# A change to a kernel

A Trainium2 kernel in raw Bass. Each change is traced through the code before it is run; then its result is given, and at the end why.

## The inputs

From the reference program:

~~~python
kernel_name = 'mk_adaln_d1_jaxref_r4_08cac4'
~~~

The reference program's inputs, by name, type and shape:

~~~text
L0_attn_X: float32 [2, 2048, 512]
L0_attn_S_n: float32 [2, 512]
L0_attn_W_Q: float32 [512, 512]
L0_attn_hh_b: float32 [512]
L0_attn_gn_weight: float32 [512]
L0_attn_gn_bias: float32 [512]
L0_ffn_lut: float32 [16]
L0_ffn_gate_idx: int32 [1376, 512]
L0_ffn_up_idx: int32 [1376, 512]
L0_ffn_down_idx: int32 [512, 1376]
L0_c: float32 [2, 512]
L0_wmod: float32 [512, 3072]
~~~

## The kernel

This version passes the check below. Parts that the changes do not touch are left out, as marked.

~~~python
from contextlib import ExitStack, contextmanager
import numpy as np
import concourse.bass as bass
from concourse import mybir
F32 = mybir.dt.float32
F16 = mybir.dt.float16
I32 = mybir.dt.int32
ALU = mybir.AluOpType
ACT = mybir.ActivationFunctionType
AX = mybir.AxisListType.X
RMAX = bass.bass_isa.ReduceOp.max
P = 128
BATCH, T, C = 2, 2048, 512
BLK = 512
A = BLK // P
K = C // P
NB = T // BLK
F = 1376
J = -(-F // P)
F_LAST = F - (J - 1) * P
GRP, GSZ = 32, 16
ROPE = 64
S = 2
G = BATCH * NB // S
LUT = 16
EPS = 1e-5
# ... lines 27 to 32 stand in the diff
        self.eng, self.sem, self.base, self.n = eng, sem, 0, 0
    def step(self, ins):
        ins.then_inc(self.sem, 1)
        self.n += 1
        self.eng.wait_ge(self.sem, self.base + self.n)
    @contextmanager
    def loop(self, first, end, per):
        start = self.base + self.n
        with self.eng.Fori(first, end) as i:
            self.base, self.n = start + (i - first) * per, 0
            yield i
            assert self.n == per, self.n
        self.base, self.n = start + (end - first) * per, 0
def reach(eng, sem, value):
    if not isinstance(value, int) or value > 0:
        eng.wait_ge(sem, value)
def build(nc, x, wq, hh_b, gn_w, gn_b, lut, idx, c_t, wmod, cos, sin, out):
    x2_dram = nc.dram_tensor("x2_dram", (BATCH, NB, P, A * C), F32, kind="Internal").ap()
    x_rows = x.rearrange("b (m p q) n -> b m p q n", p=P, q=A)
    x_toks = x.rearrange("b (m a p) n -> b m p a n", p=P, a=A)
    x2_rows = x2_dram.rearrange("b m p (q n) -> b m p q n", q=A)
    out_rows = out.rearrange("b (m p q) n -> b m p q n", p=P, q=A)
    with ExitStack() as ctx:
        def sb(name, shape, dt):
            return ctx.enter_context(nc.sbuf_tensor(name, shape, dt))
        def sem(name):
# ... lines 59 to 65 stand in the diff
        H = work[:, 0:A * C].rearrange("p (a n) -> p a n", a=A)
        hq_all = work[:, A * C:2 * A * C].bitcast(F16)
        hq = [hq_all[:, h * K * BLK:(h + 1) * K * BLK].rearrange("p (k n) -> p k n", k=K) for h in range(2)]
        R = [sb(f"R{i}", [P, A * C], F32) for i in range(2)]
        xa = sb("xa", [P, A, C], F32)
        h32 = sb("h32", [P, 2, BLK], F32)
        sq = sb("sq", [P, 2, BLK], F32)
        WQ = [sb(f"WQ{h}", [P, K, C], F16) for h in range(2)]
# ... lines 74 to 79 left out
        ident = sb("ident", [P, P], F32)
# ... lines 81 to 86 left out
        st = sb("st", [P, A, 6], F32)
        mv = sb("mv", [P, A, 2], F32)
        ls = sb("ls", [P, 5, A], F32)
        gs = sb("gs", [P, 4, A * GRP], F32)
        col = sb("col", [P, 16], F32)
        hd = sb("hd", [P, S, BLK], F32)
# ... lines 93 to 103 stand in the diff
        wq_in = sem("wq_in"); const_in = sem("const_in"); rope_in = sem("rope_in")
        mod_in = [sem(f"mod_in{s}") for s in range(6)]
# ... lines 106 to 112 stand in the diff
        ln_stats = sem("ln_stats"); xn_ready = sem("xn_ready"); xt_ready = sem("xt_ready")
        h32_ready = sem("h32_ready"); hi_ready = sem("hi_ready"); lo_ready = sem("lo_ready")
# ... lines 115 to 121 stand in the diff
        block = ctx.enter_context(nc.Block())
        LN_A = [0, 1, 2, 3, 8, 9, 10, 11]
        LN_B = [4, 5, 6, 7, 12, 13, 14, 15]
        R_A = [0, 1, 2, 3, 6, 7, 8, 9]
# ... lines 126 to 135 stand in the diff
            def x2_of_block(b, q):
                return x2_dram.rearrange("b m p (q n) -> b q p m n", q=A)[b, q]
            sp.dma_start(cT[:], c_t).then_inc(const_in, 16)
            sp.dma_start(lutS[:], lut.partition_broadcast(P)).then_inc(const_in, 16)
            sp.dma_start(hhS[:], hh_b.partition_broadcast(P)).then_inc(const_in, 16)
            sp.dma_start(gnw[:], gn_w).then_inc(const_in, 16)
            sp.dma_start(gnb[:], gn_b).then_inc(const_in, 16)
            load_x(x_toks[0, 0], 0)
            wq_f32 = hid[0][:, 0:2 * K * C].bitcast(F32).rearrange("p (k n) -> p k n", k=K)
# ... lines 145 to 218 stand in the diff
            pool.wait_ge(id_zero, 1)
            nc.gpsimd.affine_select(out=ident[:], in_=ident[:], compare_op=ALU.not_equal, fill=1.0, base=0,
# ... lines 221 to 232 stand in the diff
                for k in range(K):
                    act.wait_ge(xt_ready, K * m + k + 1)
                    reach(act, lo_ready, K * m + max(k - 1, 0))
# ... lines 236 to 242 left out
            def tanh(n, a):
                act.wait_ge(pre_tanh, A * n + a + 1)
                nc.scalar.activation(H[:, a], H[:, a], ACT.Tanh, scale=c_isq).then_inc(tanh_ready, 1)
            def square(n, a):
                act.wait_ge(centered, A * n + a + 1)
                reach(act, sq_summed, A * n + max(a - 1, 0))
                nc.scalar.activation(sq[:, a % 2], H[:, a], ACT.Square).then_inc(squared, 1)
            def silu(g, j, s):
                u = (g * J + j) * S + s
                act.wait_ge(gu_ready, u + 1)
                reach(act, hd_ready, u - 1 if g or s else u)
                nc.scalar.activation(sg[:, s], bank(GU[2 * s]), ACT.Silu, scale=c_is).then_inc(silu_ready, 1)
            def hid_hi(g, j, s):
                u = (g * J + j) * S + s
# ... lines 257 to 316 stand in the diff
            steps = Steps(dve, dstep)
            step = steps.step
# ... lines 319 to 321 left out
            def rsqrt(x_, t_, y_):
                step(v.tensor_scalar(t_.bitcast(I32), x_.bitcast(I32), 1, None, ALU.logical_shift_right))
                step(v.tensor_scalar(y_.bitcast(I32), t_.bitcast(I32), -1.0, RSQRT_SEED, ALU.mult, ALU.add))
                for _ in range(3):
# ... lines 326 to 335 stand in the diff
                    ins = v.bn_aggr(mv[:, a], st[:, a])
                step(ins)
                reach(dve, xn_ready, m)
                step(v.tensor_scalar(ls[:, 0], mv[:, :, 1], EPS, None, ALU.add))
# ... lines 340 to 349 stand in the diff
                Q = bank(QY[a % 2])
                half = ROPE // 2
                at = (q * A + a) * half
# ... lines 353 to 378 left out
            def group_scale(n, b):
                dve.wait_ge(sq_summed, A * n + A)
                step(v.tensor_scalar(gs[:, 1], gs[:, 1], 1.0 / GSZ, EPS, ALU.mult, ALU.add))
                rsqrt(gs[:, 1], gs[:, 2], gs[:, 3])
                r = gs[:, 3].rearrange("p (a g) -> p a g", a=A)
                ga = vec[:, GA, :, b].unsqueeze(2).broadcast_to((P, A, GRP))
                step(v.tensor_tensor(r, r, ga, ALU.mult))
# ... lines 386 to 397 stand in the diff
                    v.scalar_tensor_tensor(Rk, bank(TB[k % 2]), gnw[:, k:k + 1], Rk, ALU.mult, ALU.add) \
                     .then_inc(x2_ready, 1)
            def group_norm(n, q):
# ... lines 401 to 427 stand in the diff
                dve.wait_ge(silu_ready, u + 1)
                v.scalar_tensor_tensor(hd[:, s], bank(GU[2 * s + 1]), c_kappa, sg[:, s], ALU.mult, ALU.mult) \
                 .then_inc(hd_ready, 1)
            def hid_lo(g, j, s):
                u = (g * J + j) * S + s
                dve.wait_ge(hid_hi_ready, u + 1)
                at = bass.ds((j * S + s) * BLK, BLK)
                v.tensor_tensor(hid[1][:, at], hd[:, s], hid[0][:, at], ALU.subtract).then_inc(hid_ready, 1)
# ... lines 436 to 492 left out
                .then_inc(vec_ready, 1)
            for b in range(BATCH):
# ... lines 495 to 574 stand in the diff
                        reach(pe, h32_ready, K * m)
                        reach(pe, x2_ready, K * a_blocks)
                    else:
# ... lines 578 to 584 stand in the diff
                reach(pe, o_ready, y_before)
                for a in range(A):
                    reach(pe, q_taken, A * n + max(a - 1, 0))
                    for k in range(K):
                        for i, (wp, hp) in enumerate(SPLIT):
                            ins = nc.tensor.matmul(bank(QY[a % 2]), hq[hp][:, k, a * P:(a + 1) * P], WQ[wp][:, k],
                                                   start=(k == 0 and i == 0), stop=(k == K - 1 and i == 2))
                    ins.then_inc(q_ready, 1)
            def transpose_g(n, m):
                pe.wait_ge(g_ready, n + 1)
                pe.wait_ge(h32_ready, K * (m + 1))
                for k in range(K):
                    if k >= 2:
                        pe.wait_ge(x2_ready, K * n + k - 1)
                    for a in range(A):
                        ins = nc.tensor.transpose(bank(TB[k % 2])[:, a * P:(a + 1) * P],
                                                  H[:, a, k * P:(k + 1) * P], ident[:])
                    ins.then_inc(gt_ready, 1)
            def gate_up(g, j, s):
                u = (g * J + j) * S + s
                reach(pe, hd_ready, u - 1 if g or s else u)
                for t in range(2):
                    for k in range(K):
                        for i, (wp, hp) in enumerate(SPLIT):
                            at = (2 * j + t) * BLK + k * P
                            ins = nc.tensor.matmul(bank(GU[2 * s + t]), W[wp][:, bass.ds(at, P)], h2[hp][:, s, k],
                                                   start=(k == 0 and i == 0), stop=(k == K - 1 and i == 2))
                ins.then_inc(gu_ready, 1)
            def down(g, s, q, par):
# ... lines 614 to 621 left out
                ins.then_inc(y_ready, 1)
            def mod_vec(sections, slot):
                for s in sections:
                    pe.wait_ge(mod_in[s], 16)
# ... lines 626 to 632 stand in the diff
                pe.wait_ge(mod_in[s], 16)
# ... lines 634 to 698 stand in the diff
    angle = np.arange(T, dtype=np.float32)[:, None] * inv_freq[None, :]
    lay = lambda a: np.ascontiguousarray(
# ... lines 701 to 718 left out
~~~

## The check

Each version is built for the chip and then run in the instruction-level simulator with its race detector on. The run must end, and the outputs must be finite and agree with the reference within bounds. A version can fail by a data race, a semaphore race, a deadlock, NaN or inf, wrong values, a read of memory that it has not written, or a refusal by the build. The simulator fills memory that was never written with NaN and refuses most reads of bytes that still belong to an earlier tile.

## Change 1, to the kernel above

~~~diff
--- before.py
+++ after.py
@@ -27,6 +27,8 @@
 RSQRT_SEED = float(0x5F3759DF)
 EXP1 = float(1 << 23)
 SA, CA, GA, SB, CB, GB = range(6)
+NCH = 3 * J
+AHEAD = 4
 SPLIT = ((0, 0), (0, 1), (1, 0))
 class Steps:
     def __init__(self, eng, sem):
@@ -59,7 +61,9 @@
             return ctx.enter_context(nc.semaphore(name))
         w_all = sb("w_all", [P, 2 * 3 * J * BLK], F16)
         W = [w_all[:, h * 3 * J * BLK:(h + 1) * 3 * J * BLK] for h in range(2)]
-        mod_w = w_all[:, 0:2 * 6 * K * C].bitcast(F32).rearrange("p (s k n) -> p s k n", s=6, k=K)
+        MOD_AT = (0, 8, 16, 24, NCH + 16, NCH + 24)
+        mod_w = [w_all[:, at * BLK:at * BLK + 2 * K * C].bitcast(F32).rearrange("p (k n) -> p k n", k=K)
+                 for at in MOD_AT]
         hid = [sb(f"hid{h}", [P, J * S * BLK], F16) for h in range(2)]
         h2 = [sb(f"h2_{h}", [P, S, K, BLK], F16) for h in range(2)]
         work = sb("work", [P, 2 * A * C], F32)
@@ -93,11 +97,21 @@
         ps = ctx.enter_context(nc.psum_tensor("ps", [P, 8 * BLK], F32))
         def bank(i):
             return ps[:, i * BLK:(i + 1) * BLK]
-        GU, TB, QY, MASK = (0, 1, 2, 3), (4, 5), (6, 7), (4, 5, 6)
-        idxb = [h32[:, i, :].bitcast(I32) for i in range(2)]
-        bit = [sq[:, i, :].bitcast(I32) for i in range(2)]
-        pairs = [work[:, :].rearrange("p (g n) -> p g n", n=BLK)[:, g, :] for g in range(8)], \
-                [R[g // 4][:, g % 4 * BLK:(g % 4 + 1) * BLK] for g in range(8)]
+        GU, TB, QY = (0, 1, 2, 3), (4, 5), (6, 7)
+        h2_flat = [h.rearrange("p s k n -> p (s k n)").bitcast(F32) for h in h2]
+        def part(t, i):
+            return t[:, i * BLK:(i + 1) * BLK]
+        class Scratch:
+            def __init__(self, idx, bit, mask, pairs):
+                self.idx, self.bit = [i.bitcast(I32) for i in idx], [b.bitcast(I32) for b in bit]
+                self.mask, self.pairs = [m.bitcast(I32) for m in mask], pairs
+        in_attn = Scratch([part(h2_flat[0], i) for i in (0, 1)], [part(h2_flat[0], i) for i in (2, 3)],
+                          [part(h2_flat[1], i) for i in (0, 1, 2)],
+                          [[part(hid[i][:, :].bitcast(F32), g) for g in range(8)] for i in range(2)])
+        in_ffn = Scratch([h32[:, i] for i in range(2)], [sq[:, i] for i in range(2)], [xa[:, i] for i in range(3)],
+                         [[part(work, g) for g in range(8)], [part(R[g // 4], g % 4) for g in range(8)]])
+        def scratch(early):
+            return in_attn if early else in_ffn
         (c_wqmax, c_wqall, c_sq, c_isq, c_s, c_is, c_sh, c_kappa, c_kappa2, c_e, c_tmp) = \
             (col[:, i:i + 1] for i in range(11))
         x_in = sem("x_in"); rows_in = [sem("rows_in0"), sem("rows_in1")]
@@ -106,7 +120,7 @@
         idx_in = [sem("idx_in0"), sem("idx_in1")]
         x2_out = sem("x2_out"); y_out = sem("y_out")
         id_zero = sem("id_zero"); id_ready = sem("id_ready"); wq_all = sem("wq_all")
-        dstep = sem("dstep"); astep = sem("astep")
+        dstep = sem("dstep")
         silu_c = sem("silu_c"); vec_mm = sem("vec_mm"); row_mm = sem("row_mm")
         vec_ready = sem("vec_ready"); row_ready = sem("row_ready")
         wq_max = sem("wq_max"); wq_ready = sem("wq_ready"); scales_ready = sem("scales_ready")
@@ -115,7 +129,7 @@
         q_ready = sem("q_ready"); q_taken = sem("q_taken"); pre_tanh = sem("pre_tanh"); tanh_ready = sem("tanh_ready")
         centered = sem("centered"); squared = sem("squared"); sq_summed = sem("sq_summed")
         g_ready = sem("g_ready"); gt_ready = sem("gt_ready"); x2_ready = sem("x2_ready")
-        bit_ready = sem("bit_ready"); pairs_ready = sem("pairs_ready"); w_built = sem("w_built")
+        idx_used = sem("idx_used"); bit_ready = sem("bit_ready"); w_hi = sem("w_hi"); pairs_ready = sem("pairs_ready"); w_built = sem("w_built")
         gu_ready = sem("gu_ready"); silu_ready = sem("silu_ready"); hd_ready = sem("hd_ready")
         hid_hi_ready = sem("hid_hi_ready"); hid_ready = sem("hid_ready")
         y_ready = sem("y_ready"); o_ready = sem("o_ready")
@@ -126,10 +140,14 @@
         R_D = [4, 5, 10, 11, 12, 13, 14, 15]
         @block.sync
         def _(sp):
-            def load_x(src, m):
-                reach(sp, xt_ready, 4 * m)
-                sp.dma_start(xa[:], src).then_inc(x_in, 16)
-            def load_rows(r, src, count):
+            def load_x(src, m, tile=xa):
+                reach(sp, xt_ready, K * m if tile is xa else 0)
+                sp.dma_start(tile[:], src).then_inc(x_in, 16)
+            def load_idx(w, par, early):
+                reach(sp, idx_used, w - 1)
+                sp.dma_start(scratch(early).idx[par], idx[w] if isinstance(w, int) else
+                             idx[bass.ds(w, 1)].squeeze(0)).then_inc(idx_in[par], 16)
+            def load_rows(r, src):
                 sp.dma_start(R[r].rearrange("p (q n) -> p q n", q=A), src).then_inc(rows_in[r], 16)
             def rows_of_block(b, q):
                 return x.rearrange("b (m p q) n -> b q p m n", p=P, q=A)[b, q]
@@ -145,74 +163,85 @@
             sp.dma_start(wq_f32, wq.rearrange("(k p) n -> p k n", p=P)).then_inc(wq_in, 16)
             mod_v = wmod.rearrange("(k p) (s n) -> s p k n", p=P, s=6)
             for s in (SA, CA, GA):
-                sp.dma_start(mod_w[:, s], mod_v[s]).then_inc(mod_in[s], 16)
+                sp.dma_start(mod_w[s], mod_v[s]).then_inc(mod_in[s], 16)
             sp.dma_start(cosT[:], cos).then_inc(rope_in, 16)
             sp.dma_start(sinT[:], sin).then_inc(rope_in, 16)
-            load_rows(0, rows_of_block(0, 0), 0)
+            load_rows(0, rows_of_block(0, 0))
             for s in (SB, CB, GB):
-                sp.dma_start(mod_w[:, s], mod_v[s]).then_inc(mod_in[s], 16)
+                sp.dma_start(mod_w[s], mod_v[s]).then_inc(mod_in[s], 16)
+            load_idx(0, 0, True)
+            load_idx(1, 1, True)
             for q in range(NB):
-                n = q
                 if q + 1 < NB:
-                    load_x(x_toks[0, q + 1], LN_A[n] + 1)
-                    reach(sp, x2_out, 16 * n)
-                    load_rows((n + 1) % 2, rows_of_block(0, q + 1), 0)
-                sp.wait_ge(x2_ready, K * (n + 1))
-                if n:
-                    sp.wait_ge(x2_out, 16 * n)
-                sp.dma_start(x2_of_block(0, q), R[n % 2].rearrange("p (q n) -> p q n", q=A)).then_inc(x2_out, 16)
+                    load_x(x_toks[0, q + 1], q + 1)
+                    reach(sp, x2_out, 16 * q)
+                    load_rows((q + 1) % 2, rows_of_block(0, q + 1))
+                for i in range(2, AHEAD + 2):
+                    if i == AHEAD + 1:
+                        sp.wait_ge(x2_ready, K * (q + 1))
+                        sp.dma_start(x2_of_block(0, q), R[q % 2].rearrange("p (q n) -> p q n", q=A)) \
+                          .then_inc(x2_out, 16)
+                    w = AHEAD * q + i
+                    if w < AHEAD * NB:
+                        load_idx(w, w % 2, True)
             sp.wait_ge(x2_out, 16 * NB)
-            for s in range(S + 1):
-                load_x(x2_rows[0, s], LN_B[s])
-            for w in range(2):
-                if w == 0:
-                    sp.wait_ge(lo_ready, K * (LN_B[S - 1] + 1))
-                sp.dma_start(idxb[w], idx[w]).then_inc(idx_in[w], 16)
-            with sp.Fori(1, (3 * J + 1) // 2) as i:
-                for w in range(2):
-                    sp.wait_ge(w_built, 2 * i + w - 1)
-                    sp.dma_start(idxb[w], idx[bass.ds(2 * i + w, 1)].squeeze(0)).then_inc(idx_in[w], 16)
+            load_x(x2_rows[0, 0], LN_B[0])
+            load_x(x2_rows[0, 1], LN_B[1], H)
+            sp.wait_ge(lo_ready, K * (LN_B[1] + 1))
+            for w in (AHEAD * NB, AHEAD * NB + 1):
+                load_idx(w, w % 2, False)
+            with sp.Fori(AHEAD * NB // 2 + 1, NCH // 2) as i:
+                for par in range(2):
+                    load_idx(2 * i + par, par, False)
+            load_idx(NCH - 1, 0, False)
             def load_ffn_block(blk):
                 load_x(x2_rows[blk // NB, blk % NB], LN_B[blk])
+            def out_rows_of(g, s, first):
+                blk = g * S + s
+                with sp.Fori(first, first + A // 2) as q:
+                    sp.wait_ge(o_ready, blk * A + q + 1)
+                    sp.dma_start(out_rows[blk // NB, blk % NB, :, bass.ds(q, 1), :].squeeze(1),
+                                 R[R_D[blk] % 2][:, bass.ds(q * C, C)]).then_inc(y_out, 16)
             def down_io(g):
-                b = g * S // NB
-                if g + 1 < G:
-                    load_ffn_block((g + 1) * S + 1)
                 for s in range(S):
-                    r = R_D[g * S + s]
-                    m = (g * S + s) % NB
-                    with sp.Fori(0, A) as q:
-                        d = (g * S + s) * A + q
-                        sp.wait_ge(o_ready, d + 1)
-                        sp.dma_start(out_rows[b, m, :, bass.ds(q, 1), :].squeeze(1),
-                                     R[r % 2][:, bass.ds(q * C, C)]).then_inc(y_out, 16)
-                    sp.wait_ge(y_out, 16 * (g * S + s + 1) * A)
+                    out_rows_of(g, s, 0)
+                    if g + 1 < G and s == 0:
+                        load_ffn_block((g + 1) * S + 1)
+                    if g == 0 and s == 1:
+                        load_x(x_toks[1, 0], LN_A[NB])
+                    if g == 1 and s == 1:
+                        load_ffn_block(3 * S)
+                    out_rows_of(g, s, A // 2)
             def load_down_rows(g, s):
-                b = g * S // NB
-                load_rows(R_D[g * S + s] % 2, x2_rows[b, (g * S + s) % NB], 0)
+                blk = g * S + s
+                if g >= 2:
+                    sp.wait_ge(y_out, 16 * A * (blk - 1))
+                load_rows(R_D[blk] % 2, x2_rows[blk // NB, blk % NB])
             for g in range(G):
+                if g == 0:
+                    sp.wait_ge(w_built, NCH)
+                    load_ffn_block(S)
                 if g == 1:
                     for q in range(NB):
                         n = NB + q
                         if q == 0:
-                            load_x(x_toks[1, 0], LN_A[n])
-                            load_rows(R_A[n] % 2, rows_of_block(1, 0), 0)
+                            sp.wait_ge(y_out, 16 * A * (S - 1))
+                            load_rows(R_A[n] % 2, rows_of_block(1, 0))
                         if q + 1 < NB:
                             load_x(x_toks[1, q + 1], LN_A[n] + 1)
+                            if q == 0:
+                                sp.wait_ge(y_out, 16 * A * S)
                             reach(sp, x2_out, 16 * n)
-                            load_rows(R_A[n + 1] % 2, rows_of_block(1, q + 1), 0)
+                            load_rows(R_A[n + 1] % 2, rows_of_block(1, q + 1))
                         sp.wait_ge(x2_ready, K * (n + 1))
-                        sp.wait_ge(x2_out, 16 * n)
-                        sp.dma_start(x2_of_block(1, q), R[R_A[n] % 2].rearrange("p (q n) -> p q n", q=A)).then_inc(x2_out, 16)
+                        sp.dma_start(x2_of_block(1, q), R[R_A[n] % 2].rearrange("p (q n) -> p q n", q=A)) \
+                          .then_inc(x2_out, 16)
                     sp.wait_ge(x2_out, 16 * BATCH * NB)
                     load_ffn_block(2 * S)
-                if g == 2:
-                    load_ffn_block(3 * S)
-                if g == 0:
-                    sp.wait_ge(w_built, 3 * J)
                 for s in range(S):
                     load_down_rows(g, s)
                 down_io(g)
+            sp.wait_ge(y_out, 16 * A * BATCH * NB)
         @block.gpsimd
         def _(pool):
             nc.gpsimd.memset(ident[:], 0.0).then_inc(id_zero, 1)
@@ -221,12 +250,42 @@
                                     pattern=[[-1, P]], channel_multiplier=1).then_inc(id_ready, 1)
             pool.wait_ge(wq_max, 1)
             nc.gpsimd.partition_all_reduce(c_wqall, c_wqmax, P, RMAX).then_inc(wq_all, 1)
+            def split_lo(m, hi, lo):
+                for k in range(K):
+                    pool.wait_ge(hi_ready, K * m + k + 1)
+                    nc.gpsimd.tensor_tensor(lo[:, k], h32[:, k % 2], hi[:, k], ALU.subtract).then_inc(lo_ready, 1)
+            def table_lo(w, par, early):
+                pool.wait_ge(w_hi, w + 1)
+                hi, lo = (W[h][:, bass.ds(w * BLK, BLK)] for h in range(2))
+                nc.gpsimd.tensor_tensor(lo, scratch(early).pairs[par][0], hi, ALU.subtract).then_inc(w_built, 1)
+            split_lo(0, hq[0], hq[1])
+            with pool.Fori(0, NB - 1) as q:
+                table_lo(AHEAD * q, 0, True)
+                split_lo(q + 1, hq[0], hq[1])
+                for i in range(1, AHEAD):
+                    table_lo(AHEAD * q + i, i % 2, True)
+            for w in range(AHEAD * (NB - 1), AHEAD * NB):
+                table_lo(w, w % 2, True)
+            for s in range(S):
+                split_lo(LN_B[s], h2[0][:, s], h2[1][:, s])
+            with pool.Fori(AHEAD * NB // 2, NCH // 2) as i:
+                for par in range(2):
+                    table_lo(2 * i + par, par, False)
+            table_lo(NCH - 1, 0, False)
+            for g in range(G):
+                if g == 1:
+                    split_lo(LN_A[NB], hq[0], hq[1])
+                    with pool.Fori(LN_A[NB] + 1, LN_A[2 * NB - 1] + 1) as m:
+                        split_lo(m, hq[0], hq[1])
+                if g + 1 < G:
+                    for s in range(S):
+                        split_lo(LN_B[(g + 1) * S + s], h2[0][:, s], h2[1][:, s])
         @block.scalar
         def _(act):
-            def norm(m):
+            def norm(m, x_=xa):
                 act.wait_ge(ln_stats, m + 1)
                 for a in range(A):
-                    ins = nc.scalar.activation(xa[:, a], xa[:, a], ACT.Identity,
+                    ins = nc.scalar.activation(x_[:, a], x_[:, a], ACT.Identity,
                                                bias=ls[:, 3, a:a + 1], scale=ls[:, 2, a:a + 1])
                 ins.then_inc(xn_ready, 1)
             def affine(m, scale, shift, b, dest, dest_free):
@@ -257,60 +316,84 @@
                 act.wait_ge(hd_ready, u + 1)
                 nc.scalar.activation(hid[0][:, bass.ds((j * S + s) * BLK, BLK)], hd[:, s], ACT.Copy) \
                   .then_inc(hid_hi_ready, 1)
-            def pair_tables(w, par):
+            def pair_tables(w, par, early):
                 act.wait_ge(bit_ready, w + 1)
                 reach(act, w_built, w - 1)
+                s_ = scratch(early)
                 for g in range(8):
-                    ins = nc.scalar.activation(pairs[par][g], bit[par], ACT.Identity,
+                    ins = nc.scalar.activation(s_.pairs[par][g], s_.bit[par], ACT.Identity,
                                                bias=lutS[:, 2 * g:2 * g + 1], scale=lutD[:, g:g + 1])
                 ins.then_inc(pairs_ready, 1)
+            def tanh_squares(n):
+                tanh(n, 0); tanh(n, 1); square(n, 0); tanh(n, 2)
+                square(n, 1); tanh(n, 3); square(n, 2); square(n, 3)
             act.wait_ge(const_in, 80)
             nc.scalar.activation(cT[:], cT[:], ACT.Silu).then_inc(silu_c, 1)
             act.wait_ge(vec_ready, 1)
-            with act.Fori(0, NB) as q:
-                norm(q)
-                affine(q, CA, SA, 0, hq[0], lambda: act.wait_ge(q_ready, A * q))
-                tanh(q, 0); tanh(q, 1); square(q, 0); tanh(q, 2)
-                square(q, 1); tanh(q, 3); square(q, 2); square(q, 3)
+            norm(0)
+            affine(0, CA, SA, 0, hq[0], lambda: None)
+            pair_tables(0, 0, True)
+            with act.Fori(0, NB - 1) as q:
+                norm(q + 1)
+                pair_tables(AHEAD * q + 1, 1, True)
+                tanh_squares(q)
+                affine(q + 1, CA, SA, 0, hq[0], lambda: act.wait_ge(q_ready, A * q + A))
+                for i in range(2, AHEAD + 1):
+                    pair_tables(AHEAD * q + i, i % 2, True)
+            w = AHEAD * (NB - 1)
+            pair_tables(w + 1, 1, True)
+            tanh_squares(NB - 1)
+            for i in range(2, AHEAD):
+                pair_tables(w + i, i % 2, True)
             act.wait_ge(vec_ready, 2)
+            act.wait_ge(w_built, AHEAD * NB)
             for s in range(S):
-                norm(LN_B[s])
+                norm(LN_B[s], H if s else xa)
                 affine(LN_B[s], CB, SB, 0, h2[0][:, s], lambda: None)
-            norm(LN_B[S])
-            for w in range(3):
-                pair_tables(w, w % 2)
-            with act.Fori(0, (J - 1) // 2) as it:
-                for jj in range(2):
-                    for t in range(3):
-                        w = 3 + 3 * jj + t
-                        pair_tables(6 * it + w, w % 2)
-                    j = 2 * it + jj
-                    silu(0, j, 0); silu(0, j, 1); hid_hi(0, j, 0); hid_hi(0, j, 1)
-            silu(0, J - 1, 0); silu(0, J - 1, 1); hid_hi(0, J - 1, 0); hid_hi(0, J - 1, 1)
+            first = AHEAD * NB
+            pair_tables(first, 0, False)
+            with act.Fori(0, (NCH - 1 - first) // 2) as j:
+                for s in range(S):
+                    silu(0, j, s)
+                    pair_tables(first + 2 * j + s + 1, (s + 1) % 2, False)
+                    hid_hi(0, j, s)
+            with act.Fori((NCH - 1 - first) // 2, J) as j:
+                for s in range(S):
+                    silu(0, j, s)
+                    hid_hi(0, j, s)
+            def gate_units(g, first, end):
+                with act.Fori(first, end) as j:
+                    for s in range(S):
+                        silu(g, j, s)
+                        hid_hi(g, j, s)
             for g in range(G):
                 if g == 1:
-                    with act.Fori(0, NB) as q:
+                    norm(LN_A[NB])
+                    gate_units(g, 0, 1)
+                    affine(LN_A[NB], CA, SA, 1, hq[0], lambda: None)
+                    gate_units(g, 1, 2)
+                    def attn_unit(q, i):
+                        j = 2 + 2 * q + i // S
+                        silu(g, j, i % S)
+                        hid_hi(g, j, i % S)
+                    with act.Fori(0, NB - 1) as q:
                         n, m = NB + q, LN_A[NB] + q
-                        norm(m)
-                        silu(g, 2 * q, 0); hid_hi(g, 2 * q, 0)
-                        affine(m, CA, SA, 1, hq[0], lambda: act.wait_ge(q_ready, A * n))
-                        silu(g, 2 * q, 1); hid_hi(g, 2 * q, 1)
-                        tanh(n, 0); tanh(n, 1); square(n, 0); tanh(n, 2)
-                        square(n, 1); tanh(n, 3); square(n, 2); square(n, 3)
-                        silu(g, 2 * q + 1, 0); hid_hi(g, 2 * q + 1, 0)
-                        silu(g, 2 * q + 1, 1); hid_hi(g, 2 * q + 1, 1)
-                if g > 0:
-                    if g + 1 < G:
-                        norm(LN_B[(g + 1) * S])
-                    with act.Fori(2 * NB if g == 1 else 0, J) as j:
-                        for s in range(S):
-                            silu(g, j, s)
-                            hid_hi(g, j, s)
+                        norm(m + 1)
+                        tanh_squares(n)
+                        attn_unit(q, 0)
+                        affine(m + 1, CA, SA, 1, hq[0], lambda: act.wait_ge(q_ready, A * n + A))
+                        for i in range(1, 2 * S):
+                            attn_unit(q, i)
+                    tanh_squares(2 * NB - 1)
+                    for i in range(2 * S):
+                        attn_unit(NB - 1, i)
+                    gate_units(g, 2 + 2 * NB, J)
+                if g > 1:
+                    gate_units(g, 0, J)
                 if g + 1 < G:
                     for s in range(S):
                         blk = (g + 1) * S + s
-                        if s:
-                            norm(LN_B[blk])
+                        norm(LN_B[blk])
                         affine(LN_B[blk], CB, SB, blk // NB, h2[0][:, s], lambda: None)
         @block.vector
         def _(dve):
@@ -326,10 +409,10 @@
                     step(v.tensor_tensor(t_, y_, y_, ALU.mult))
                     step(v.scalar_tensor_tensor(t_, t_, -0.5, x_, ALU.mult, ALU.mult))
                     step(v.scalar_tensor_tensor(y_, t_, 1.5, y_, ALU.add, ALU.mult))
-            def stats(m):
+            def stats(m, x_=xa):
                 dve.wait_ge(x_in, 16 * m + 16)
                 for a in range(A):
-                    ins = v.bn_stats(st[:, a], xa[:, a])
+                    ins = v.bn_stats(st[:, a], x_[:, a])
                 step(ins)
                 alone()
                 for a in range(A):
@@ -340,10 +423,6 @@
                 rsqrt(ls[:, 0], ls[:, 1], ls[:, 2])
                 v.scalar_tensor_tensor(ls[:, 3], mv[:, :, 0], -1.0, ls[:, 2], ALU.mult, ALU.mult) \
                  .then_inc(ln_stats, 1)
-            def split_lo(m, hi, lo):
-                for k in range(K):
-                    dve.wait_ge(hi_ready, K * m + k + 1)
-                    v.tensor_tensor(lo[:, k], h32[:, k % 2], hi[:, k], ALU.subtract).then_inc(lo_ready, 1)
             def rope_relu(n, q, a):
                 reach(dve, pre_tanh, A * n + a)
                 dve.wait_ge(q_ready, A * n + a + 1)
@@ -386,12 +465,13 @@
                 Hg = H.rearrange("p a (g e) -> p (a g) e", e=GSZ)
                 v.tensor_tensor(Hg, Hg, gs[:, 3].unsqueeze(2).broadcast_to((P, A * GRP, GSZ)), ALU.mult) \
                  .then_inc(g_ready, 1)
-            def residual(n, b, r, loads):
+            def rows_ready(n, b, r, loads):
                 dve.wait_ge(rows_in[r], 16 * loads)
                 for k in range(K):
                     Rk = R[r][:, k * C:(k + 1) * C]
                     ins = v.scalar_tensor_tensor(Rk, gaB[:, b], gnb[:, k:k + 1], Rk, ALU.mult, ALU.add)
                 step(ins)
+            def residual(n, r):
                 for k in range(K):
                     Rk = R[r][:, k * C:(k + 1) * C]
                     dve.wait_ge(gt_ready, K * n + k + 1)
@@ -401,27 +481,26 @@
                 rope_relu(n, q, 0); rope_relu(n, q, 1); center(n, 0); rope_relu(n, q, 2)
                 center(n, 1); sum_squares(n, 0); rope_relu(n, q, 3); center(n, 2)
                 sum_squares(n, 1); center(n, 3); sum_squares(n, 2); sum_squares(n, 3)
-            def low_bit(w, par, count):
-                dve.wait_ge(idx_in[par], 16 * count)
-                v.tensor_scalar(bit[par], idxb[par], 1, None, ALU.bitwise_and).then_inc(bit_ready, 1)
-            def build_chunk(w, par, slot, nxt):
+            def low_bit(w, par, early):
+                dve.wait_ge(idx_in[par], 16 * ((w - par) // 2 + 1) if isinstance(w, int) else 8 * (w - par) + 16)
+                s_ = scratch(early)
+                v.tensor_scalar(s_.bit[par], s_.idx[par], 1, None, ALU.bitwise_and).then_inc(bit_ready, 1)
+            def build_chunk(w, par, early, more=True):
+                s_ = scratch(early)
                 for i in range(3):
-                    ins = v.tensor_scalar(bank(MASK[i]).bitcast(I32), idxb[par], 2 << i, None, ALU.bitwise_and)
-                if nxt is not None:
-                    step(ins)
-                    low_bit(*nxt)
-                else:
-                    step(ins)
+                    ins = v.tensor_scalar(s_.mask[i], s_.idx[par], 2 << i, None, ALU.bitwise_and)
+                ins.then_inc(idx_used, 1)
+                if more:
+                    low_bit(w + 1, 1 - par, early)
+                dve.wait_ge(idx_used, w + 1)
                 dve.wait_ge(pairs_ready, w + 1)
-                g = pairs[par]
+                g = s_.pairs[par]
                 for level, span in ((0, 1), (1, 2), (2, 4)):
                     alone()
                     for at in range(0, 8, 2 * span):
-                        ins = v.copy_predicated(g[at], bank(MASK[level]).bitcast(I32), g[at + span])
+                        ins = v.copy_predicated(g[at], s_.mask[level], g[at + span])
                     step(ins)
-                hi, lo = (W[h][:, bass.ds(slot * BLK, BLK)] for h in range(2))
-                step(v.tensor_scalar(hi, g[0], 1.0, None, ALU.mult))
-                v.tensor_tensor(lo, g[0], hi, ALU.subtract).then_inc(w_built, 1)
+                v.tensor_scalar(W[0][:, bass.ds(w * BLK, BLK)], g[0], 1.0, None, ALU.mult).then_inc(w_hi, 1)
             def hidden(g, j, s):
                 u = (g * J + j) * S + s
                 reach(dve, hid_ready, u - 1 if g or s else u)
@@ -495,80 +574,96 @@
                 dve.wait_ge(row_mm, b + 1)
                 step(gate_of(gaB[:, b], bank(GU[b]), hd[:, 0], hd[:, 1]))
             dve.wait_ge(rope_in, 32)
-            stats_steps, per_rope, per_center = 14, 2, 2
-            per_a = 14 + 4 * 2 + 4 * 2 + 13 + 1
-            with steps.loop(0, NB // 2, 2 * per_a) as it:
-                for half in range(2):
-                    q = 2 * it + half
-                    split_lo(q, hq[0], hq[1])
-                    group_norm(q, q)
-                    group_scale(q, 0)
-                    residual(q, 0, half, it + 1)
+            low_bit(0, 0, True)
+            def attn_block(q, half, last):
+                w = AHEAD * q
+                if not last:
                     stats(q + 1)
+                build_chunk(w, 0, True)
+                group_norm(q, q)
+                group_scale(q, 0)
+                build_chunk(w + 1, 1, True)
+                rows_ready(q, 0, half, (q - half) // 2 + 1)
+                residual(q, half)
+                for i in range(2, AHEAD):
+                    build_chunk(w + i, i % 2, True, not last or i + 1 < AHEAD)
+            attn_block(0, 0, False)
+            attn_block(1, 1, False)
+            attn_block(2, 0, False)
+            attn_block(3, 1, True)
             dve.wait_ge(vec_mm, 2)
             v.tensor_copy(vec[:, SB], vps[:, SB])
             v.tensor_scalar(vec[:, CB], vps[:, CB], 1.0, None, ALU.add).then_inc(vec_ready, 1)
             for b in range(BATCH):
                 dve.wait_ge(row_mm, BATCH + b + 1)
                 step(gate_of(gbB[:, b], bank(GU[2 + b]), hd[:, 0], hd[:, 1]))
-            split_lo(LN_B[0], h2[0][:, 0], h2[1][:, 0])
-            stats(LN_B[1])
-            split_lo(LN_B[1], h2[0][:, 1], h2[1][:, 1])
-            stats(LN_B[S])
-            def slot_of(j, t):
-                return 2 * j + t if t < 2 else 2 * J + j
-            low_bit(0, 0, 1)
-            for w in range(3):
-                build_chunk(w, w % 2, slot_of(0, w), (w + 1, (w + 1) % 2, (w + 1) // 2 + 1))
-            with steps.loop(0, (J - 1) // 2, 6 * 5) as it:
-                for jj in range(2):
-                    for t in range(3):
-                        w = 3 + 3 * jj + t
-                        build_chunk(6 * it + w, w % 2, slot_of(2 * it + 1 + jj, t),
-                                    (6 * it + w + 1, (w + 1) % 2, 3 * it + (w + 1) // 2 + 1))
-                    j = 2 * it + jj
-                    hidden(0, j, 0); hidden(0, j, 1); hid_lo(0, j, 0); hid_lo(0, j, 1)
+            stats(LN_B[0])
+            stats(LN_B[1], H)
+            first = AHEAD * NB
+            low_bit(first, 0, False)
+            def tables_unit(j, s, lo):
+                build_chunk(first + 2 * j + s, s % 2, False)
+                hidden(0, j, s)
+                if lo:
+                    hid_lo(0, j - (1 - s), 1 - s)
+            tables_unit(0, 0, False)
+            tables_unit(0, 1, True)
+            with steps.loop(1, (NCH - 1 - first) // 2, 6) as j:
+                for s in range(S):
+                    tables_unit(j, s, True)
+            build_chunk(NCH - 1, 0, False, False)
             for h in range(2):
-                ins = v.memset(W[h][F_LAST:P, (3 * J - 1) * BLK:], 0.0)
+                if h:
+                    dve.wait_ge(w_built, NCH)
+                ins = v.memset(W[h][F_LAST:P, (NCH - 1) * BLK:], 0.0)
             ins.then_inc(w_built, 1)
-            hidden(0, J - 1, 0); hidden(0, J - 1, 1); hid_lo(0, J - 1, 0); hid_lo(0, J - 1, 1)
+            with steps.loop((NCH - 1 - first) // 2, J, 0) as j:
+                for s in range(S):
+                    hidden(0, j, s)
+                    hid_lo(0, j - (1 - s), 1 - s)
+            hid_lo(0, J - 1, 1)
+            def gate_units(g, first, end):
+                with steps.loop(first, end, 0) as j:
+                    for s in range(S):
+                        hidden(g, j, s)
+                        hid_lo(g, j, s)
             for g in range(G):
                 b = g * S // NB
                 if g == 1:
                     stats(LN_A[NB])
-                    with steps.loop(0, NB // 2, 2 * (4 * 2 + 4 * 2 + 13 + 1 + 14)) as it:
-                        for half in range(2):
-                            q = 2 * it + half
-                            n, m = NB + q, LN_A[NB] + q
-                            hidden(g, 2 * q, 0); hid_lo(g, 2 * q, 0)
-                            split_lo(m, hq[0], hq[1])
-                            hidden(g, 2 * q, 1); hid_lo(g, 2 * q, 1)
-                            group_norm(n, q)
-                            hidden(g, 2 * q + 1, 0); hid_lo(g, 2 * q + 1, 0)
-                            group_scale(n, 1)
-                            hidden(g, 2 * q + 1, 1); hid_lo(g, 2 * q + 1, 1)
-                            residual(n, 1, half, 3 + it + 1)
+                    gate_units(g, 0, 2)
+                    def attn_unit(q, i):
+                        j = 2 + 2 * q + i // S
+                        hidden(g, j, i % S)
+                        hid_lo(g, j, i % S)
+                    def attn_block(q, half, last):
+                        n, m = NB + q, LN_A[NB] + q
+                        if not last:
                             stats(m + 1)
-                if g > 0:
-                    if g == 2:
-                        stats(LN_B[(g + 1) * S])
-                    with steps.loop(2 * NB if g == 1 else 0, J, 0) as j:
-                        for s in range(S):
-                            hidden(g, j, s)
-                            hid_lo(g, j, s)
+                        group_norm(n, q)
+                        attn_unit(q, 0)
+                        group_scale(n, 1)
+                        rows_ready(n, 1, half, (R_A[NB] + q - half) // 2 + 1)
+                        attn_unit(q, 1)
+                        residual(n, half)
+                        attn_unit(q, 2)
+                        attn_unit(q, 3)
+                    for q in range(NB):
+                        attn_block(q, q % 2, q == NB - 1)
+                    gate_units(g, 2 + 2 * NB, J)
+                if g > 1:
+                    gate_units(g, 0, J)
                 for s in range(S):
                     blk, nxt = g * S + s, (g + 1) * S + s
                     if g + 1 < G:
-                        split_lo(LN_B[nxt], h2[0][:, s], h2[1][:, s])
-                        if s + 1 < S:
-                            stats(LN_B[nxt + 1])
+                        stats(LN_B[nxt])
                     dve.wait_ge(rows_in[R_D[blk] % 2], 16 * (R_D[blk] // 2 + 1))
                     with steps.loop(0, A // 2, 2) as i:
                         for par in range(2):
                             down_out(g, s, 2 * i + par, b, par)
         @block.tensor
         def _(pe):
-            def transpose_x(m, a_blocks):
+            def transpose_x(m, a_blocks, x_=xa):
                 pe.wait_ge(xn_ready, m + 1)
                 for k in range(K):
                     if k < 2:
@@ -578,7 +673,7 @@
                         pe.wait_ge(h32_ready, K * m + k - 1)
                     for a in range(A):
                         ins = nc.tensor.transpose(bank(TB[k % 2])[:, a * P:(a + 1) * P],
-                                                  xa[:, a, k * P:(k + 1) * P], ident[:])
+                                                  x_[:, a, k * P:(k + 1) * P], ident[:])
                     ins.then_inc(xt_ready, 1)
             def project(n, m, y_before):
                 pe.wait_ge(lo_ready, K * (m + 1))
@@ -626,7 +721,7 @@
                     for kb in range(K):
                         at = (slot(s) * K + kb) * BATCH
                         for k in range(K):
-                            ins = nc.tensor.matmul(bank(QY[1])[:, at:at + BATCH], mod_w[:, s, k, kb * P:(kb + 1) * P],
+                            ins = nc.tensor.matmul(bank(QY[1])[:, at:at + BATCH], mod_w[s][:, k, kb * P:(kb + 1) * P],
                                                    cT[:, k], start=k == 0, stop=k == K - 1)
                 ins.then_inc(vec_mm, 1)
             def mod_row(s, first):
@@ -634,65 +729,81 @@
                 for b in range(BATCH):
                     for k in range(K):
                         ins = nc.tensor.matmul(bank(GU[first + b]), cT[:, k, b:b + 1].broadcast_to((P, P)),
-                                               mod_w[:, s, k], start=k == 0, stop=k == K - 1)
+                                               mod_w[s][:, k], start=k == 0, stop=k == K - 1)
                     ins.then_inc(row_mm, 1)
             pe.wait_ge(silu_c, 1)
             pe.wait_ge(id_ready, 1)
             mod_vec((SA, CA, GA), lambda s: s)
             mod_row(GA, 0)
             pe.wait_ge(wq_ready, 1)
-            with pe.Fori(0, NB) as q:
-                transpose_x(q, q)
+            transpose_x(0, 0)
+            with pe.Fori(0, NB - 1) as q:
                 project(q, q, 0)
-                transpose_g(q, q)
+                transpose_x(q + 1, q)
+                transpose_g(q, q + 1)
+            project(NB - 1, NB - 1, 0)
+            transpose_g(NB - 1, NB - 1)
             pe.wait_ge(q_taken, A * NB)
             mod_vec((SB, CB), lambda s: s)
             mod_row(GB, 2)
             pe.wait_ge(vec_ready, 2)
             transpose_x(LN_B[0], NB)
-            transpose_x(LN_B[1], NB)
             for g in range(G):
                 if g == 0:
-                    pe.wait_ge(lo_ready, K * (LN_B[1] + 1))
-                    with pe.Fori(0, J) as j:
-                        pe.wait_ge(w_built, 3 * j + 2)
+                    for s in range(S):
+                        if s:
+                            transpose_x(LN_B[s], NB, H)
+                        pe.wait_ge(lo_ready, K * (LN_B[s] + 1))
+                        gate_up(g, 0, s)
+                    with pe.Fori(1, J) as j:
+                        pe.wait_ge(w_built, 2 * j + 2)
                         for s in range(S):
                             gate_up(g, j, s)
-                    pe.wait_ge(w_built, 3 * J + 1)
+                    pe.wait_ge(w_built, NCH + 1)
+                else:
+                    pe.wait_ge(lo_ready, K * (LN_B[S * g + 1] + 1))
                 if g == 1:
-                    pe.wait_ge(lo_ready, K * (LN_B[S * g + 1] + 1))
-                    with pe.Fori(0, NB) as q:
+                    for s in range(S):
+                        gate_up(g, 0, s)
+                    transpose_x(LN_A[NB], NB)
+                    for s in range(S):
+                        gate_up(g, 1, s)
+                    def attn_block(q, last):
                         n, m = NB + q, LN_A[NB] + q
-                        gate_up(g, 2 * q, 0)
-                        transpose_x(m, n)
-                        gate_up(g, 2 * q, 1)
                         project(n, m, A * S * g)
-                        gate_up(g, 2 * q + 1, 0)
-                        gate_up(g, 2 * q + 1, 1)
-                        transpose_g(n, m)
-                if g > 0:
-                    pe.wait_ge(lo_ready, K * (LN_B[S * g + 1] + 1))
-                    with pe.Fori(2 * NB if g == 1 else 0, J) as j:
+                        gate_up(g, 2 + 2 * q, 0)
+                        if not last:
+                            transpose_x(m + 1, n)
+                        gate_up(g, 2 + 2 * q, 1)
+                        gate_up(g, 3 + 2 * q, 0)
+                        transpose_g(n, m if last else m + 1)
+                        gate_up(g, 3 + 2 * q, 1)
+                    with pe.Fori(0, NB - 1) as q:
+                        attn_block(q, False)
+                    attn_block(NB - 1, True)
+                    for s in range(S):
+                        gate_up(g, J - 1, s)
+                if g > 1:
+                    with pe.Fori(0, J) as j:
                         for s in range(S):
                             gate_up(g, j, s)
                 pe.wait_ge(hid_ready, (g + 1) * J * S)
                 for s in range(S):
-                    nxt = (g + 1) * S + s
+                    down(g, s, 0, 0)
+                    down(g, s, 1, 1)
                     if g + 1 < G:
-                        transpose_x(LN_B[nxt], NB if g < 1 else 2 * NB)
-                    with pe.Fori(0, A // 2) as i:
-                        down(g, s, 2 * i, 0)
-                        down(g, s, 2 * i + 1, 1)
+                        transpose_x(LN_B[(g + 1) * S + s], NB if g < 1 else 2 * NB)
+                    down(g, s, 2, 0)
+                    down(g, s, 3, 1)
 _INS = {"x": "L0_attn_X", "wq": "L0_attn_W_Q", "hh_b": "L0_attn_hh_b", "lut": "L0_ffn_lut", "wmod": "L0_wmod"}
 def chunks(gate_idx, up_idx, down_idx):
     def padded(a):
         return np.concatenate([a, np.zeros((J * P - F,) + a.shape[1:], a.dtype)])
     def by_channel(a):
         return padded(a).reshape(J, P, K, P).transpose(0, 3, 2, 1)
-    down = padded(np.ascontiguousarray(down_idx.T)).reshape(J, P, K, P)
-    parts = [by_channel(gate_idx), by_channel(up_idx), down]
-    order = np.stack([a.reshape(J, P, BLK) for a in parts], axis=1).reshape(3 * J, P, BLK)
-    return np.concatenate([order, np.zeros((1, P, BLK), order.dtype)])
+    down = padded(np.ascontiguousarray(down_idx.T)).reshape(J, P, K * P)
+    gate_up = np.stack([by_channel(gate_idx), by_channel(up_idx)], axis=1).reshape(2 * J, P, BLK)
+    return np.concatenate([gate_up, down])
 def rope_tables():
     e = (np.arange(0, ROPE, 2, dtype=np.float32) / np.float32(ROPE)).astype(np.float64)
     inv_freq = (1 / (np.float64(10000) ** e).astype(np.float32)).astype(np.float32)
~~~

### Trace

1. The diff, hunk by hunk.
- Constants: `NCH = 3 * J` = 33, `AHEAD = 4`.
- `mod_w` becomes six views of `w_all` at `MOD_AT`.
- `MASK` in PSUM goes. `Scratch` holds idx, bit, mask and pairs in h2/hid (early) or h32/sq/xa/work/R (ffn).
- Semaphores: `astep` goes; `idx_used` and `w_hi` arrive.
- sync: `load_x` takes a `tile`; `load_idx` added; row, x2, output and FFN loads reordered, with `y_out` waits moved.
- gpsimd: takes `split_lo` and the low half of the tables.
- scalar and vector: attention software-pipelined, 16 chunks built in it, 17 in FFN group 0.
- tensor: `transpose_x` one block ahead, `x_` may be H; `down` unrolled.
- Host `chunks`: gate/up interleaved, then down; no padding chunk.

2. Does an early table overwrite modulation weights still wanted? A section is 2·4·512 = 4096 F16 = 8 chunks. SA, CA, GA, SB take chunks 0–31 by eights; CB takes 49–56, GB 57–64. Early tables write W[0] chunks 0–15 and W[1] chunks 33–48, so only SA and CA are covered. ACT builds pairs after `act.wait_ge(vec_ready, 1)`, and the hi write needs those pairs. FFN chunk 16 onwards comes after DVE's `vec_mm` 2 and last `row_mm` wait. This closes.

3. Are the early scratch views in range? h2 is 2·4·512 F16 = 2048 F32, four parts; indices 0–3 and 0–2 fit. hid is 11264 F16, eleven F32 parts; eight are used. `wq_f32` shares hid[0]; its consumers are left out, so nothing is asserted there. h2 and hid are handed over to the FFN by `act.wait_ge(w_built, AHEAD * NB)` before ACT writes h2. No SBUF allocation grows.

4. Can the attention pipeline deadlock? Take q=0. DVE does stats(1), then chunk 0, which needs `pairs_ready` 1; ACT has issued that after affine(0). Chunk 0 performs low_bit(1) before its wait, so ACT's pair_tables(1) can run. Pool's table_lo(0) then split_lo(1) follow w_hi 1 and hi_ready. PE's transpose_x(1) needs xn_ready 2, given by norm(1) at the head of ACT's loop. transpose_g(0) waits `h32_ready` 8, given by affine(1), which follows tanh_squares(0) and q_ready 4. At chunk 3 DVE wants idx 4; SP issues it (i=4) after idx_used 3, before its x2_ready wait. At q=3, `more` is false for chunk 15 and no idx 16 is sought early. No cycle.

5. Is the idx buffer overwritten too early? `reach(sp, idx_used, w - 1)` admits load w only when the masks of w−2 completed, and low_bit(w−2) stands before those on DVE's FIFO queue. Only one load per `idx_in[par]` is outstanding per wait: low_bit(w) is what lets chunk w be used, and w+2 needs that. Closed.

6. Do the FFN scratch views collide at the switch? idx 16 goes to h32 after `lo_ready` 24, so transposes, affine and split_lo of blocks LN_B[0]=4 and LN_B[1]=5 are finished; xa, H and h32 are free. R was stored, by `sp.wait_ge(x2_out, 16 * NB)`. Closed by that chain through idx_in and bit_ready.

7. Now the loads just before that:
`load_x(x2_rows[0, 0], LN_B[0])`
`load_x(x2_rows[0, 1], LN_B[1], H)`
Both do `.then_inc(x_in, 16)`. The first reaches xt_ready 16. For the second, `K * m if tile is xa else 0` gives 0, so `reach` emits no wait. Both DMAs are in flight at once on one semaphore. Four loads (m=0..3) have left x_in at 64. DVE's stats(4) executes `dve.wait_ge(x_in, 16 * m + 16)`, that is x_in ≥ 80.

8. Can both DMAs feed that 80? Is there a queue order that saves it? The Trainium skill's DMA page says completion is not FIFO per issuing engine, and that with two DMAs sharing a semaphore a wait for the first can pass on the second's early engine increments. Eight increments from each already give 80, with half of xa not landed. Nothing between the two issues waits on x_in or on DVE. In the old version each load waited `xt_ready` 4·m, which needs stats of the preceding block, so only one x_in load was outstanding at a time. That protection is gone here. The wait can be met by different increments: a semaphore race, present on every schedule because SP issues both back to back.

9. Is it repeated? After group 0, eight output DMAs are issued without an intervening total wait, and then SP does `sp.wait_ge(y_out, 16 * A * (S - 1))` = 64 with all eight (128) issued. Block 1's increments can meet it. The later `sp.wait_ge(y_out, 16 * A * (blk - 1))` has the same form. The former code waited for the complete issued total each time. These come later in the run.

10. Tail of the tables. `build_chunk(NCH - 1, 0, False, False)` ends with the hi write and `w_hi` 33. Pool's table_lo(32) then reads W[0] chunk 32 on all 128 partitions. DVE's loop waits `w_built` 33 only `if h:`; for h=0, `v.memset(W[h][F_LAST:P, (NCH - 1) * BLK:], 0.0)` writes W[0] partitions 96–127 at once. Nothing orders that write against Pool's read: a data race, though later than step 7. The second memset is ordered by its wait.

11. Remaining counts. The tables loop has `per` 6: two chunks with three steps each, agreeing. FFN chunks run 16..31 over eight trips, and chunk 32 after. PE waits `2 * j + 2` for gate/up chunks 2j and 2j+1, matching the new host order. Pool operands are all SBUF, so the PSUM ban is not touched.

12. Weighing: no build refusal or deadlock is found in the printed lines. The earliest fault is the pair of x_in loads before stats(LN_B[0]), certain to be in flight together; then the unguarded memset of W[0], then the partial y_out waits. The forecast is a failure by semaphore race, with a data race as the nearest alternative, since the same missing order also exposes xa.

Verdict before the run: it fails with a semaphore race (chance of passing: 5 in 100).

### Result

The version failed with a semaphore race.

~~~text
SemaphoreRace: DVE (I-2731) waits for semaphore $100 x_in >= 80, which can be met by SP (I-119) (incremented it to 80) and also by SP (I-120) (incremented it to 96): on hardware the wait may pass after either.
~~~

## Trying a fix

Steps 7 and 8 found it: SP (I-119) is the xa load raising `x_in` to 80, SP (I-120) the H load raising it to 96, and I-2731 is the wait in `stats(4)`. The patch also mends steps 9 and 10, plus `hidden`'s unreachable `hid_ready` count.

~~~diff
--- before.py
+++ after.py
@@ -187,4 +187,5 @@
             sp.wait_ge(x2_out, 16 * NB)
             load_x(x2_rows[0, 0], LN_B[0])
+            sp.wait_ge(x_in, 16 * LN_B[1])
             load_x(x2_rows[0, 1], LN_B[1], H)
             sp.wait_ge(lo_ready, K * (LN_B[1] + 1))
@@ -205,4 +206,5 @@
             def down_io(g):
                 for s in range(S):
+                    reach(sp, y_out, 16 * A * (g * S + s))
                     out_rows_of(g, s, 0)
                     if g + 1 < G and s == 0:
@@ -504,5 +506,5 @@
             def hidden(g, j, s):
                 u = (g * J + j) * S + s
-                reach(dve, hid_ready, u - 1 if g or s else u)
+                reach(dve, hid_ready, u - 1)
                 dve.wait_ge(silu_ready, u + 1)
                 v.scalar_tensor_tensor(hd[:, s], bank(GU[2 * s + 1]), c_kappa, sg[:, s], ALU.mult, ALU.mult) \
@@ -613,7 +615,6 @@
                     tables_unit(j, s, True)
             build_chunk(NCH - 1, 0, False, False)
+            dve.wait_ge(w_built, NCH)
             for h in range(2):
-                if h:
-                    dve.wait_ge(w_built, NCH)
                 ins = v.memset(W[h][F_LAST:P, (NCH - 1) * BLK:], 0.0)
             ins.then_inc(w_built, 1)
~~~

SP now counts 80 before issuing the H load, each block's stores finish before the next block's, and both memsets follow Pool's last read. `hidden(0, 1, 0)` asked `hid_ready` 2 with only one `hid_lo` before it; `u - 1` suffices for reusing `hd[:, s]`. No new wait depends on later work of its own engine. A pass is likely; left-out lines remain the risk. Chance of passing: 77 in 100.

The patched version passed the check.

The run confirms that the patched version passes in the simulator; it was not run on a chip. The patch cures the `x_in` fault by order and gives up the overlap of the xa and H loads. It also holds each block's stores until the previous block's have landed. The hunks for `y_out`, the memsets and `hid_ready` were not tested alone, so none is proven by itself.

## Why change 1 failed

A wait is sound only if the increments that it counts are the sole ones that can meet it, or any other is ordered after it or after those counted. The message shows this rule at work, and the Trainium skill's DMA page gives its ground: with two DMAs on one semaphore, the later one's engine increments can fill the count early. Before the change, `xt_ready` 4·m kept one load open. By that page a chip could compute statistics from stale xa (not run).

The trace in hindsight. The forecast was right. Steps 7 and 8 decided it.

Step 9 is partly false. "has the same form" fails for odd blocks: at blk 5 the wait is 16·4·4 = 256 with 256 issued, at blk 7 384 of 384. Only blk 4 (192 of 256) and blk 6 (320 of 384) wait on part. The wait for 64 of 128 stands.

Step 12's "no build refusal or deadlock is found in the printed lines" missed one. In the tables loop `hidden(0, j, 0)` waits for `hid_ready` 2·j, while DVE has run only 2·j − 1 `hid_lo` calls and runs the next one after that wait. By the code DVE would stop at j = 1. The race was reported first, so no run showed this.

The results do not settle steps 9 and 10: no version with those faults alone was run. In the patched version SP waits for the full `y_out` total before each block's stores, and `dve.wait_ge(w_built, NCH)` precedes both memsets.

To carry over. When a change removes or skips the wait that kept DMAs on one semaphore apart, check at each wait on that semaphore that every increment it does not count is ordered after the wait or after the increments that it counts.
